# A change to a kernel

A Trainium2 kernel in raw Bass. Each change is traced through the code before it is run; then its result is given, and at the end why.

## The inputs

The reference program's inputs, by name, type and shape:

~~~text
dense_ctx: float32 [512, 16]
ids: int32 [512, 32]
tbl_0: float32 [1000, 128]
tbl_1: float32 [1250, 128]
tbl_2: float32 [1250, 128]
tbl_3: float32 [125000, 128]
tbl_4: float32 [12500, 128]
tbl_5: float32 [1000, 128]
tbl_6: float32 [12500, 128]
tbl_7: float32 [12500, 128]
tbl_8: float32 [12500, 128]
tbl_9: float32 [12500, 128]
tbl_10: float32 [1250, 128]
tbl_11: float32 [1000, 128]
tbl_12: float32 [1000, 128]
tbl_13: float32 [1000, 128]
tbl_14: float32 [1250, 128]
tbl_15: float32 [12500, 128]
tbl_16: float32 [1250, 128]
tbl_17: float32 [1250, 128]
tbl_18: float32 [1250, 128]
tbl_19: float32 [12500, 128]
tbl_20: float32 [12500, 128]
tbl_21: float32 [1000, 128]
tbl_22: float32 [1000, 128]
tbl_23: float32 [1000, 128]
tbl_24: float32 [1250, 128]
tbl_25: float32 [1250, 128]
tbl_26: float32 [1000, 128]
tbl_27: float32 [1000, 128]
tbl_28: float32 [1000, 128]
tbl_29: float32 [1250, 128]
tbl_30: float32 [1250, 128]
tbl_31: float32 [1250, 128]
W_top1: float32 [512, 512]
b_top1: float32 [512]
W_top2: float32 [512, 256]
b_top2: float32 [256]
W_top3: float32 [256, 1]
~~~

## The kernel

This version passes the check below.

~~~python
import concourse.bass as bass
from concourse import mybir
from contextlib import ExitStack
P = 128
B, F, D = 512, 32, 128
ROWS = [1000, 1250, 1250, 125000, 12500, 1000, 12500, 12500, 12500, 12500, 1250, 1000, 1000, 1000,
        1250, 12500, 1250, 1250, 1250, 12500, 12500, 1000, 1000, 1000, 1250, 1250, 1000, 1000,
        1000, 1250, 1250, 1250]
PICK = 13
PICKED = sorted(range(F), key=lambda f: (ROWS[f], f))[:PICK]
GATHERED = [f for f in range(F) if f not in PICKED]
SLOTS = GATHERED + PICKED
GF = len(GATHERED)
KR = [-(-ROWS[f] // P) for f in PICKED]
KRMAX = max(KR)
CHUNK0 = [sum(KR[:t]) for t in range(PICK + 1)]
STEPS = sorted(set(KR))
PIECE = 2
PIECES0 = KR[0] // PIECE
BY_ACT = [1 + t % 2 if t else 0 for t in range(PICK)]
ACT0 = [sum(BY_ACT[:t]) for t in range(PICK + 1)]
GRP, BLK = 64, 128
GROUPS, BLOCKS = B // GRP, B // BLK
TB, SUB = 4, 32
MORE = GF - 4 * TB
BANKS = 1 + BLK // SUB
NB = BLOCKS * BANKS
TILES = [TB if k % BANKS else MORE for k in range(NB)]
TILE0 = [sum(TILES[:k]) for k in range(NB + 1)]
TURNED = PICK - 1
TABLES_HELD, IDS_HELD, HOT, AWAY, ROWS_HELD = 3, 4, 12, 6, 8
CTX = 16
PAIR_K = 16
PC = F * PAIR_K // P
H1, H2 = 512, 256
N1, N2 = H1 // P, H2 // P
PARTS = [(0, 2), (2, 3), (3, 4)]
def build(nc, row_ids, pick_ids, tables, picked, context, w1, w2, small, y):
    f32, f32r, i32 = mybir.dt.float32, mybir.dt.float32r, mybir.dt.int32
    ALU = mybir.AluOpType
    ACT = mybir.ActivationFunctionType
    ctx = ExitStack()
    with ctx:
        def sb(name, shape, dt):
            return ctx.enter_context(nc.sbuf_tensor(name, shape, dt))
        def pb(name):
            return ctx.enter_context(nc.psum_tensor(name, [P, B], f32))
        def sem(name):
            return ctx.enter_context(nc.semaphore(name))
        ident = sb("ident", [P, P], f32)
        id_sb = sb("id_sb", [P, 2, TILE0[NB]], i32)
        row_no = sb("row_no", [P, TILE0[NB]], i32)
        rows = sb("rows", [P, ROWS_HELD, TB, D], f32)
        emb = sb("emb", [P, B, F], f32)
        own_row_i = sb("own_row_i", [P, len(STEPS), KRMAX], i32)
        own_row = sb("own_row", [P, len(STEPS), KRMAX], f32)
        less_row = sb("less_row", [P, len(STEPS), KRMAX], f32)
        pick_id_i = sb("pick_id_i", [PICK, B], i32)
        pick_id = sb("pick_id", [PICK, B], f32r)
        select = sb("select", [PICK, PICK], f32r)
        home = sb("home", [P, 2, 2 * F, BLK // 4], f32)
        table = home[:, :, :, :].rearrange("p i c g -> p (i c g)")[:, 0:TABLES_HELD * KRMAX * D].rearrange(
            "p (t n) -> p t n", t=TABLES_HELD)
        high = sb("high", [P, TABLES_HELD, KRMAX * D], f32r)
        low = sb("low", [P, TABLES_HELD, KRMAX * D], f32r)
        onehot = sb("onehot", [P, HOT, B], f32r)
        away = sb("away", [P, AWAY, B], mybir.dt.float16)
        dot_sb = home
        pairs = sb("pairs", [P, BLOCKS, 4, PC, BLK // 4], f32)
        w1_sb = sb("w1_sb", [P, PC, H1], f32)
        w2_sb = sb("w2_sb", [P, N1, H2], f32)
        small_sb = sb("small_sb", [P, N1 + 2 * N2], f32)
        h1 = sb("h1", [P, N1, B], f32)
        h2 = sb("h2", [P, N2, B], f32)
        y_row = sb("y_row", [1, B], f32)
        b1 = small_sb[:, 0:N1]
        b2 = small_sb[:, N1:N1 + N2]
        w3 = small_sb[:, N1 + N2:N1 + 2 * N2]
        turn_ps = [pb(f"turn_ps{i}") for i in range(2)]
        dot_ps = [[pb(f"dot_ps{i}{j}") for j in range(2)] for i in range(2)]
        pick_ps = [pb(f"pick_ps{i}") for i in range(2)]
        id_ps = [dot_ps[i % 2][i // 2] for i in range(IDS_HELD)]
        h1_ps = [[pick_ps[n // 2][:, 2 * BLK * (n % 2):2 * BLK * (n % 2 + 1)] for n in range(N1)],
                 [pick_ps[0][:, BLK * n:BLK * (n + 1)] for n in range(N1)],
                 [bank[:, 0:BLK] for bank in (turn_ps[0], turn_ps[1], dot_ps[0][0], dot_ps[0][1])]]
        h2_ps = [[pick_ps[1][:, 2 * BLK * n:2 * BLK * (n + 1)] for n in range(N2)],
                 [pick_ps[0][:, BLK * n:BLK * (n + 1)] for n in range(N2)],
                 [bank[:, 0:BLK] for bank in (dot_ps[1][0], dot_ps[1][1])]]
        y_ps = [pick_ps[1][0:1, 0:2 * BLK], pick_ps[1][0:1, 2 * BLK:3 * BLK], pick_ps[0][0:1, 2 * BLK:3 * BLK]]
        dot_out = [nc.dram_tensor(f"dot_out{r}", (4, F * (F + 1), BLK // 4), f32).ap() for r in range(BLOCKS)]
        row_ids_in = sem("row_ids_in")
        pick_ids_in = sem("pick_ids_in")
        piece_in = [sem(f"piece_in{j}") for j in range(PIECES0)]
        table_in = [sem(f"table_in{t}") for t in range(PICK)]
        context_in = sem("context_in")
        weights_in = sem("weights_in")
        rows_in = [sem(f"rows_in{i}") for i in range(ROWS_HELD)]
        stored = sem("stored")
        ident_ready = sem("ident_ready")
        own_rows_made = sem("own_rows_made")
        own_row_ready = sem("own_row_ready")
        less_row_ready = sem("less_row_ready")
        row_no_ready = sem("row_no_ready")
        pick_id_ready = sem("pick_id_ready")
        spread = sem("spread")
        high_ready = sem("high_ready")
        low_ready = sem("low_ready")
        onehot_dve = sem("onehot_dve")
        away_ready = sem("away_ready")
        onehot_act = sem("onehot_act")
        picked_done = sem("picked_done")
        pick_emb_ready = sem("pick_emb_ready")
        turned = sem("turned")
        emb_ready = sem("emb_ready")
        dots = sem("dots")
        dots_act = sem("dots_act")
        dots_dve = sem("dots_dve")
        dots_stored = [sem(f"dots_stored{r}") for r in range(BLOCKS)]
        pairs_in = [sem(f"pairs_in{r}") for r in range(BLOCKS)]
        h1_done = sem("h1_done")
        h1_act = sem("h1_act")
        h1_dve = sem("h1_dve")
        h2_done = sem("h2_done")
        h2_act = sem("h2_act")
        h2_dve = sem("h2_dve")
        y_done = sem("y_done")
        y_copied = sem("y_copied")
        def width(t):
            return KR[t] * D
        def parts_made(t):
            return PIECES0 + t
        def by_dve(t):
            return CHUNK0[t] - ACT0[t]
        def samples(part):
            r0, r1 = PARTS[part]
            return slice(BLK * r0, BLK * r1)
        def copy_dots(copy, grp, j):
            at = GRP // 4 * (grp % 2) + GRP // 8 * j
            return copy(dot_sb[:, grp // 2 % 2, :, at:at + GRP // 8],
                        dot_ps[grp % 2][j][:, :].rearrange("p (g c) -> p c g", c=2 * F))
        block = ctx.enter_context(nc.Block())
        @block.sync
        def _(sp):
            def table_load(t):
                if t >= TABLES_HELD:
                    sp.wait_ge(low_ready, parts_made(t - TABLES_HELD))
                sp.dma_start(table[:, t % TABLES_HELD, 0:width(t)],
                             picked[P * CHUNK0[t]:P * CHUNK0[t + 1], :].rearrange("(p k) d -> p (k d)", k=KR[t])
                             ).then_inc(table_in[t], 16)
            sp.dma_start(id_sb[:, :, :], row_ids).then_inc(row_ids_in, 16)
            sp.dma_start(pick_id_i[:, :], pick_ids).then_inc(pick_ids_in, 16)
            first = picked[0:P * KR[0], :].rearrange("(p k) d -> p (k d)", k=KR[0])
            n = PIECE * D
            for j in range(PIECES0):
                sp.dma_start(table[:, 0, n * j:n * (j + 1)], first[:, n * j:n * (j + 1)]).then_inc(piece_in[j], 16)
            for t in range(1, PICK):
                table_load(t)
            for r in range(BLOCKS):
                sp.dma_start(dot_out[r][:, F * F:F * F + CTX, :], context[r]).then_inc(context_in, 16)
            sp.dma_start(small_sb[:, :], small).then_inc(weights_in, 16)
            for c in (0, 2):
                sp.dma_start(w1_sb[:, c:c + 2, :], w1[:, c:c + 2, :]).then_inc(weights_in, 16)
            sp.dma_start(w2_sb[:, :, :], w2.rearrange("(c p) n -> p c n", p=P)).then_inc(weights_in, 16)
            sp.wait_ge(context_in, 16 * BLOCKS)
            for r in range(BLOCKS):
                sp.wait_ge(dots_act, 2 * r + 2)
                sp.wait_ge(dots_dve, 2 * r + 2)
                for s in range(4):
                    sp.dma_start(dot_out[r][s, 0:F * F, :].rearrange("(a j) g -> a j g", j=F),
                                 dot_sb[32 * s:32 * s + 32, r % 2, F * (s % 2):F * (s % 2) + F, :]
                                 ).then_inc(dots_stored[r], 16)
                sp.wait_ge(dots_stored[r], 64)
                skewed = dot_out[r].rearrange("s (a x) g -> a s x g", x=F + 1)
                for q in range(4):
                    sp.dma_start(pairs[32 * q:32 * q + 32, r, :, :, :].rearrange("a s c g -> a s (c g)"),
                                 skewed[:, :, 1 + PC * q:1 + PC * (q + 1), :].rearrange("a s c g -> a s (c g)")
                                 ).then_inc(pairs_in[r], 16)
            sp.wait_ge(y_copied, 2)
            sp.dma_start(y.rearrange("b o -> o b"), y_row[:, :]).then_inc(stored, 16)
            sp.wait_ge(stored, 16)
        @block.gpsimd
        def _(pool):
            for i, k in enumerate(STEPS):
                pool.iota(own_row_i[:, i, 0:k], [[1, k]], base=0, channel_multiplier=k).then_inc(own_rows_made, 1)
            pool.memset(ident[:, :], 0.0).then_inc(ident_ready, 1)
            pool.wait_ge(ident_ready, 1)
            pool.affine_select(out=ident[:, :], in_=ident[:, :], compare_op=ALU.not_equal, fill=1.0,
                               base=0, pattern=[[-1, P]], channel_multiplier=1).then_inc(ident_ready, 1)
            pool.wait_ge(row_no_ready, 1)
            for k in range(NB):
                if k >= ROWS_HELD:
                    pool.wait_ge(turned, k - ROWS_HELD + 1)
                for i in range(TILES[k]):
                    c = TILE0[k] + i
                    pool.indirect_dma_start(
                        rows[:, k % ROWS_HELD, i, :], None, tables,
                        bass.IndirectOffsetOnAxis(ap=row_no[:, c:c + 1], axis=0)
                    ).then_inc(rows_in[k % ROWS_HELD], 16)
        @block.vector
        def _(dve):
            def split_low(t, a, b):
                at = t % TABLES_HELD
                dve.tensor_tensor(low[:, at, a:b], table[:, at, a:b], high[:, at, a:b],
                                  ALU.subtract).then_inc(low_ready, 1)
            def make_onehots(t, k0, k1):
                i = STEPS.index(KR[t])
                for k in range(k0, k1):
                    c = CHUNK0[t] + k
                    if c >= HOT:
                        dve.wait_ge(picked_done, c - HOT + 1)
                    dve.tensor_scalar(onehot[:, c % HOT, :], id_ps[t % IDS_HELD][:, :], own_row[:, i, k:k + 1],
                                      None, ALU.is_equal).then_inc(onehot_dve, 1)
            def relu(out, sums, bias, n):
                return dve.tensor_scalar(out, sums, bias[:, n:n + 1], 0.0, ALU.add, ALU.max)
            def dots_out(grp):
                dve.wait_ge(dots, 2 * grp + 2)
                if grp >= 4:
                    dve.wait_ge(dots_stored[grp // 2 - 2], 64)
                copy_dots(dve.tensor_copy, grp, 1).then_inc(dots_dve, 1)
            dve.wait_ge(own_rows_made, len(STEPS))
            for i, k in enumerate(STEPS):
                dve.tensor_copy(own_row[:, i, 0:k], own_row_i[:, i, 0:k]).then_inc(own_row_ready, 1)
            dve.wait_ge(row_ids_in, 16)
            dve.tensor_tensor(row_no[:, :], id_sb[:, 0, :], id_sb[:, 1, :].bitcast(f32), ALU.add).then_inc(row_no_ready, 1)
            dve.wait_ge(own_row_ready, len(STEPS))
            for i, k in enumerate(STEPS):
                dve.tensor_scalar(less_row[:, i, 0:k], own_row[:, i, 0:k], -1.0, None, ALU.mult).then_inc(less_row_ready, 1)
            dve.wait_ge(spread, 1)
            for j in range(PIECES0):
                make_onehots(0, PIECE * j, min(PIECE * (j + 1), KR[0] - BY_ACT[0]))
                dve.wait_ge(high_ready, j + 1)
                split_low(0, PIECE * D * j, PIECE * D * (j + 1))
            for t in range(1, PICK):
                dve.wait_ge(high_ready, parts_made(t))
                if t >= TABLES_HELD:
                    dve.wait_ge(picked_done, CHUNK0[t - TABLES_HELD + 1])
                split_low(t, 0, width(t))
                dve.wait_ge(spread, t + 1)
                dve.wait_ge(away_ready, ACT0[t + 1])
                make_onehots(t, 0, KR[t] - BY_ACT[t])
            for grp in range(GROUPS - 2):
                dots_out(grp)
            dve.wait_ge(h1_done, 1)
            for n in (0, 1):
                last = relu(h1[:, n, samples(0)], h1_ps[0][n], b1, n)
            last.then_inc(h1_dve, 1)
            dots_out(GROUPS - 2)
            dve.wait_ge(h1_done, 3)
            for n in range(N1):
                last = relu(h1[:, n, samples(1)], h1_ps[1][n], b1, n)
            last.then_inc(h1_dve, 1)
            dots_out(GROUPS - 1)
            for n in (1, 3):
                dve.wait_ge(h1_done, 4 + n)
                relu(h1[:, n, samples(2)], h1_ps[2][n], b1, n).then_inc(h1_dve, 1)
            dve.wait_ge(h2_done, 4)
            relu(h2[:, 1, samples(2)], h2_ps[2][1], b2, 1).then_inc(h2_dve, 1)
        @block.scalar
        def _(act):
            def copy(out, in_):
                return act.activation(out, in_, ACT.Copy)
            def relu(out, sums, bias, n):
                return act.activation(out, sums, ACT.Relu, bias=bias[:, n:n + 1])
            def split_high(t):
                act.wait_ge(table_in[t], 16)
                if t >= TABLES_HELD:
                    act.wait_ge(picked_done, CHUNK0[t - TABLES_HELD + 1])
                at = t % TABLES_HELD
                copy(high[:, at, 0:width(t)], table[:, at, 0:width(t)]).then_inc(high_ready, 1)
            def make_away(t):
                i, first = STEPS.index(KR[t]), KR[t] - BY_ACT[t]
                act.wait_ge(spread, t + 1)
                for k in range(first, KR[t]):
                    m = ACT0[t] + k - first
                    if m >= AWAY:
                        act.wait_ge(onehot_act, m - AWAY + 1)
                    act.activation(away[:, m % AWAY, :], id_ps[t % IDS_HELD][:, :], ACT.Abs,
                                   bias=less_row[:, i, k:k + 1]).then_inc(away_ready, 1)
            def make_onehots(t):
                for m in range(ACT0[t], ACT0[t + 1]):
                    c = CHUNK0[t + 1] - ACT0[t + 1] + m
                    act.wait_ge(away_ready, m + 1)
                    if c >= HOT:
                        act.wait_ge(picked_done, c - HOT + 1)
                    act.activation(onehot[:, c % HOT, :], away[:, m % AWAY, :], ACT.Relu, bias=1.0, scale=-1.0
                                   ).then_inc(onehot_act, 1)
            def pick_out(t):
                act.wait_ge(picked_done, CHUNK0[t + 1])
                copy(emb[:, :, GF + t], pick_ps[t % 2][:, :]).then_inc(pick_emb_ready, 1)
            def emb_out(k):
                act.wait_ge(turned, k + 1)
                r, u = divmod(k, BANKS)
                if u == 0:
                    out = emb[:, BLK * r:BLK * (r + 1), 4 * TB:GF].rearrange("p b f -> p f b")
                    in_ = turn_ps[k % 2][:, 0:MORE * P].rearrange("p (f b) -> p f b", f=MORE)
                else:
                    b0 = BLK * r + SUB * (u - 1)
                    out = emb[:, b0:b0 + SUB, 0:4 * TB].rearrange("p b (i f) -> p i b f", i=TB)
                    in_ = turn_ps[k % 2][:, :].rearrange("p (i b f) -> p i b f", i=TB, f=4)
                copy(out, in_).then_inc(emb_ready, 1)
            def dots_out(grp):
                act.wait_ge(dots, 2 * grp + 1)
                if grp >= 4:
                    act.wait_ge(dots_stored[grp // 2 - 2], 64)
                copy_dots(copy, grp, 0).then_inc(dots_act, 1)
            act.wait_ge(ident_ready, 2)
            copy(select[:, :], ident[0:PICK, 0:PICK]).then_inc(pick_id_ready, 1)
            act.wait_ge(pick_ids_in, 16)
            copy(pick_id[:, :], pick_id_i[:, :]).then_inc(pick_id_ready, 1)
            for j in range(PIECES0):
                act.wait_ge(piece_in[j], 16)
                n = PIECE * D
                copy(high[:, 0, n * j:n * (j + 1)], table[:, 0, n * j:n * (j + 1)]).then_inc(high_ready, 1)
            act.wait_ge(less_row_ready, len(STEPS))
            make_away(1)
            split_high(1)
            make_away(2)
            split_high(2)
            for t in range(PICK):
                if t + 1 < PICK:
                    make_onehots(t + 1)
                pick_out(t)
                if t:
                    emb_out(t - 1)
                if t + 3 < PICK:
                    make_away(t + 3)
                    split_high(t + 3)
            emb_out(TURNED)
            dots_out(0)
            dots_out(1)
            emb_out(TURNED + 1)
            dots_out(2)
            dots_out(3)
            for k in range(TURNED + 2, NB - 5):
                emb_out(k)
            dots_out(4)
            dots_out(5)
            emb_out(NB - 5)
            emb_out(NB - 4)
            act.wait_ge(h1_done, 2)
            for n in (2, 3):
                last = relu(h1[:, n, samples(0)], h1_ps[0][n], b1, n)
            last.then_inc(h1_act, 1)
            emb_out(NB - 3)
            dots_out(6)
            emb_out(NB - 2)
            dots_out(7)
            emb_out(NB - 1)
            for part in (0, 1):
                act.wait_ge(h2_done, part + 1)
                for n in range(N2):
                    last = relu(h2[:, n, samples(part)], h2_ps[part][n], b2, n)
                last.then_inc(h2_act, 1)
            act.wait_ge(y_done, 1)
            copy(y_row[:, 0:3 * BLK].rearrange("p (r g s) -> p r s g", r=3, s=4),
                 pick_ps[1][0:1, 0:3 * BLK].rearrange("p (r s g) -> p r s g", r=3, s=4)).then_inc(y_copied, 1)
            for n in (0, 2):
                act.wait_ge(h1_done, 4 + n)
                relu(h1[:, n, samples(2)], h1_ps[2][n], b1, n).then_inc(h1_act, 1)
            act.wait_ge(h2_done, 3)
            relu(h2[:, 0, samples(2)], h2_ps[2][0], b2, 0).then_inc(h2_act, 1)
            act.wait_ge(y_done, 2)
            copy(y_row[:, 3 * BLK:B].rearrange("p (g s) -> p s g", s=4),
                 y_ps[2].rearrange("p (s g) -> p s g", s=4)).then_inc(y_copied, 1)
        @block.tensor
        def _(pe):
            def spread_ids(t):
                pe.matmul(id_ps[t % IDS_HELD][:, :], select[:, t:t + 1].broadcast_to([PICK, P]), pick_id[:, :],
                          start=True, stop=True).then_inc(spread, 1)
            def pick(t):
                if t >= 2:
                    pe.wait_ge(pick_emb_ready, t - 1)
                if t:
                    pe.wait_ge(low_ready, parts_made(t))
                at, out = t % TABLES_HELD, pick_ps[t % 2][:, :]
                own = KR[t] - BY_ACT[t]
                for k in range(KR[t]):
                    c = CHUNK0[t] + k
                    if t == 0 and k % PIECE == 0:
                        pe.wait_ge(low_ready, k // PIECE + 1)
                    if k < own:
                        pe.wait_ge(onehot_dve, by_dve(t) + k + 1)
                    else:
                        pe.wait_ge(onehot_act, ACT0[t] + k - own + 1)
                    pe.matmul(out, high[:, at, D * k:D * (k + 1)], onehot[:, c % HOT, :],
                              start=(k == 0), stop=False)
                    pe.matmul(out, low[:, at, D * k:D * (k + 1)], onehot[:, c % HOT, :],
                              start=False, stop=(k == KR[t] - 1)).then_inc(picked_done, 1)
            def turn(k):
                pe.wait_ge(rows_in[k % ROWS_HELD], 16 * sum(TILES[k % ROWS_HELD:k + 1:ROWS_HELD]))
                if k >= 2:
                    pe.wait_ge(emb_ready, k - 1)
                for i in range(TILES[k]):
                    last = pe.transpose(turn_ps[k % 2][:, i * P:(i + 1) * P], rows[:, k % ROWS_HELD, i, :], ident[:, :])
                last.then_inc(turned, 1)
            def dot(grp, j):
                r, half = divmod(2 * grp + j, BANKS - 1)
                pe.wait_ge(emb_ready, BANKS * r + half + 2)
                if grp >= 2:
                    if j == 0:
                        pe.wait_ge(dots_act, grp - 1)
                    else:
                        pe.wait_ge(dots_dve, grp - 1)
                for i in range(GRP // 4):
                    g, h = divmod(i, 2)
                    b = GRP * grp + GRP // 2 * j + 2 * i
                    e = emb[:, b:b + 2, :].rearrange("p b f -> p (b f)")
                    out = dot_ps[grp % 2][j][64 * h:64 * h + 64, 64 * g:64 * g + 64]
                    last = pe.matmul(out, e, e, start=True, stop=True, tile_position=(0, 64 * h))
                last.then_inc(dots, 1)
            def dot_group(grp):
                dot(grp, 0)
                dot(grp, 1)
            def sum1(part, n):
                r0, r1 = PARTS[part]
                for c in range(PC):
                    last = pe.matmul(h1_ps[part][n], w1_sb[:, c, n * P:(n + 1) * P], pairs[:, r0:r1, :, c, :],
                                     start=(c == 0), stop=(c == PC - 1))
                return last
            def sum2(part, n, c):
                return pe.matmul(h2_ps[part][n], w2_sb[:, c, n * P:(n + 1) * P], h1[:, c, samples(part)],
                                 start=(c == 0), stop=(c == N1 - 1))
            def sum3(part):
                for c in range(N2):
                    last = pe.matmul(y_ps[part], w3[:, c:c + 1], h2[:, c, samples(part)],
                                     start=(c == 0), stop=(c == N2 - 1))
                return last
            pe.wait_ge(ident_ready, 2)
            pe.wait_ge(pick_id_ready, 2)
            for t in range(IDS_HELD):
                spread_ids(t)
            for t in range(PICK):
                pick(t)
                if t + IDS_HELD < PICK:
                    spread_ids(t + IDS_HELD)
                if t:
                    turn(t - 1)
            pe.wait_ge(pick_emb_ready, PICK)
            turn(TURNED)
            dot_group(0)
            dot_group(1)
            turn(TURNED + 1)
            dot_group(2)
            dot_group(3)
            for k in range(TURNED + 2, NB - 5):
                turn(k)
            dot_group(4)
            dot_group(5)
            turn(NB - 5)
            turn(NB - 4)
            pe.wait_ge(weights_in, 64)
            pe.wait_ge(pairs_in[0], 64)
            pe.wait_ge(pairs_in[1], 64)
            sum1(0, 0)
            sum1(0, 1).then_inc(h1_done, 1)
            sum1(0, 2)
            sum1(0, 3).then_inc(h1_done, 1)
            turn(NB - 3)
            dot_group(6)
            turn(NB - 2)
            dot(7, 0)
            pe.wait_ge(h1_dve, 1)
            pe.wait_ge(h1_act, 1)
            pe.wait_ge(pairs_in[2], 64)
            for n in range(N1):
                last = sum1(1, n)
            last.then_inc(h1_done, 1)
            turn(NB - 1)
            dot(7, 1)
            for n in range(N2):
                for c in range(N1):
                    last = sum2(0, n, c)
            last.then_inc(h2_done, 1)
            pe.wait_ge(h1_dve, 2)
            for n in range(N2):
                for c in range(N1):
                    last = sum2(1, n, c)
            last.then_inc(h2_done, 1)
            pe.wait_ge(h2_act, 2)
            sum3(0)
            sum3(1).then_inc(y_done, 1)
            pe.wait_ge(pairs_in[3], 64)
            pe.wait_ge(emb_ready, NB)
            pe.wait_ge(dots_dve, GROUPS)
            pe.wait_ge(dots_act, GROUPS)
            for n in range(N1):
                sum1(2, n).then_inc(h1_done, 1)
            for c in range(N1):
                if c % 2:
                    pe.wait_ge(h1_dve, 3 + c // 2)
                else:
                    pe.wait_ge(h1_act, 2 + c // 2)
                for n in range(N2):
                    last = sum2(2, n, c)
                    if c == N1 - 1:
                        last.then_inc(h2_done, 1)
            pe.wait_ge(h2_act, 3)
            pe.wait_ge(h2_dve, 1)
            sum3(2).then_inc(y_done, 1)
def layout(inputs):
    import numpy as np
    ids = np.asarray(inputs["ids"])
    tbl = [np.asarray(inputs[f"tbl_{f}"]) for f in range(F)]
    start = np.cumsum([0] + [ROWS[f] for f in GATHERED])[:GF].astype(np.float32)
    def by_gather(a):
        tiles = []
        for r in range(BLOCKS):
            of = a[BLK * r:BLK * (r + 1)]
            tiles += [of[:, f] for f in range(4 * TB, GF)]
            tiles += [of[SUB * u:SUB * (u + 1), 4 * i:4 * i + 4].reshape(P) for u in range(BLK // SUB) for i in range(TB)]
        return np.stack(tiles, axis=1)
    starts = by_gather(np.broadcast_to(start, (B, GF)))
    row_ids = np.stack([by_gather(ids[:, GATHERED]), starts.view(ids.dtype)], axis=1)
    order = np.arange(B).reshape(BLOCKS, BLK // 4, 4).transpose(0, 2, 1).reshape(B)
    context = np.asarray(inputs["dense_ctx"])[order].T.reshape(CTX, BLOCKS, 4, BLK // 4).transpose(1, 2, 0, 3)
    w_top1 = np.asarray(inputs["W_top1"])
    place = np.zeros((F, F), np.int64)
    iu, ju = np.triu_indices(F, k=1)
    place[iu, ju] = place[ju, iu] = np.arange(len(iu))
    w1 = np.zeros((F, PAIR_K, H1), w_top1.dtype)
    for a in range(F - 1):
        for k in range(PAIR_K):
            i, j = divmod((F + 1) * a + k + 1, F)
            w1[a, k] = w_top1[place[SLOTS[i], SLOTS[j]]]
    w1[F - 1] = w_top1[len(iu):]
    small = np.concatenate([np.asarray(inputs["b_top1"]).reshape(N1, P).T,
                            np.asarray(inputs["b_top2"]).reshape(N2, P).T,
                            np.asarray(inputs["W_top3"]).reshape(N2, P).T], axis=1)
    return {
        "row_ids": np.ascontiguousarray(row_ids),
        "pick_ids": np.ascontiguousarray(ids[:, PICKED].T),
        "tables": np.concatenate([tbl[f] for f in GATHERED]),
        "picked": np.concatenate([np.pad(tbl[f], ((0, P * k - ROWS[f]), (0, 0))) for f, k in zip(PICKED, KR)]),
        "context": np.ascontiguousarray(context),
        "w1": np.ascontiguousarray(w1.reshape(F, 4, PC, H1).transpose(1, 0, 2, 3).reshape(P, PC, H1)),
        "w2": np.asarray(inputs["W_top2"]),
        "small": np.ascontiguousarray(small),
    }
def kernel(**inputs):
    import concourse.bacc as bacc
    from concourse.bass_utils import run_bass_kernel_spmd
    nc = bacc.Bacc("TRN2", target_bir_lowering=False, num_devices=1)
    arrays = layout(inputs)
    aps = [nc.dram_tensor(n, a.shape, mybir.dt.from_np(a.dtype), kind="ExternalInput").ap()
           for n, a in arrays.items()]
    y = nc.dram_tensor("y", (B, 1), mybir.dt.float32, kind="ExternalOutput").ap()
    build(nc, *aps, y)
    return run_bass_kernel_spmd(nc, [arrays], core_ids=[0]).results[0]["y"]
~~~

## The check

Each version is built for the chip and then run in the instruction-level simulator with its race detector on. The run must end, and the outputs must be finite and agree with the reference within bounds. A version can fail by a data race, a semaphore race, a deadlock, NaN or inf, wrong values, a read of memory that it has not written, or a refusal by the build. The simulator fills memory that was never written with NaN and refuses most reads of bytes that still belong to an earlier tile. The race detector takes semaphore waits and drains, with what follows from them, as order. Queue order serves between TensorE's matmuls and transposes, except in the row-tile case below; on another engine it does not order a compute instruction's write after an earlier compute instruction's read, whatever the distance. It also counts as data races, when nothing orders them, two engines on one PSUM bank and 32-partition quadrant, reads included; two matmuls from different row tiles of one tiling mode into one bank and quadrant; and two Pool instructions in which different Q7 cores both read or both write the same 16 partitions, the cores being counted from each operand's start partition. A wait on an engine's compute instruction covers its earlier compute instructions. Most reads of SBUF or PSUM bytes last written under another tensor's name are refused, padding included.

## Change 1, to the kernel above

~~~diff
--- before.py
+++ after.py
@@ -34,7 +34,11 @@
 PC = F * PAIR_K // P
 H1, H2 = 512, 256
 N1, N2 = H1 // P, H2 // P
-PARTS = [(0, 2), (2, 3), (3, 4)]
+PARTS = [4, 3, 1]
+GRP0 = [sum(PARTS[:i]) for i in range(len(PARTS) + 1)]
+PART_OF = [i for i, n in enumerate(PARTS) for _ in range(n)]
+SIZE = [GRP * n for n in PARTS]
+PAIRS0 = [PC * GRP * GRP0[i] for i in range(len(PARTS) + 1)]
 def build(nc, row_ids, pick_ids, tables, picked, context, w1, w2, small, y):
     f32, f32r, i32 = mybir.dt.float32, mybir.dt.float32r, mybir.dt.int32
     ALU = mybir.AluOpType
@@ -58,15 +62,16 @@
         pick_id_i = sb("pick_id_i", [PICK, B], i32)
         pick_id = sb("pick_id", [PICK, B], f32r)
         select = sb("select", [PICK, PICK], f32r)
-        home = sb("home", [P, 2, 2 * F, BLK // 4], f32)
-        table = home[:, :, :, :].rearrange("p i c g -> p (i c g)")[:, 0:TABLES_HELD * KRMAX * D].rearrange(
-            "p (t n) -> p t n", t=TABLES_HELD)
+        home = sb("home", [P, 2 * F * GRP], f32)
+        table = home[:, 0:TABLES_HELD * KRMAX * D].rearrange("p (t n) -> p t n", t=TABLES_HELD)
         high = sb("high", [P, TABLES_HELD, KRMAX * D], f32r)
         low = sb("low", [P, TABLES_HELD, KRMAX * D], f32r)
         onehot = sb("onehot", [P, HOT, B], f32r)
         away = sb("away", [P, AWAY, B], mybir.dt.float16)
-        dot_sb = home
-        pairs = sb("pairs", [P, BLOCKS, 4, PC, BLK // 4], f32)
+        at0 = [0, 0, F * SIZE[1] // 2]
+        dot_sb = [home[:, at0[i]:at0[i] + F * SIZE[i] // 2].rearrange("p (c g) -> p c g", c=2 * F) for i in range(3)]
+        all_pairs = sb("pairs", [P, PAIRS0[3]], f32)
+        pairs = [all_pairs[:, PAIRS0[i]:PAIRS0[i + 1]].rearrange("p (s c g) -> p s c g", s=4, c=PC) for i in range(3)]
         w1_sb = sb("w1_sb", [P, PC, H1], f32)
         w2_sb = sb("w2_sb", [P, N1, H2], f32)
         small_sb = sb("small_sb", [P, N1 + 2 * N2], f32)
@@ -80,14 +85,15 @@
         dot_ps = [[pb(f"dot_ps{i}{j}") for j in range(2)] for i in range(2)]
         pick_ps = [pb(f"pick_ps{i}") for i in range(2)]
         id_ps = [dot_ps[i % 2][i // 2] for i in range(IDS_HELD)]
-        h1_ps = [[pick_ps[n // 2][:, 2 * BLK * (n % 2):2 * BLK * (n % 2 + 1)] for n in range(N1)],
-                 [pick_ps[0][:, BLK * n:BLK * (n + 1)] for n in range(N1)],
-                 [bank[:, 0:BLK] for bank in (turn_ps[0], turn_ps[1], dot_ps[0][0], dot_ps[0][1])]]
-        h2_ps = [[pick_ps[1][:, 2 * BLK * n:2 * BLK * (n + 1)] for n in range(N2)],
-                 [pick_ps[0][:, BLK * n:BLK * (n + 1)] for n in range(N2)],
-                 [bank[:, 0:BLK] for bank in (dot_ps[1][0], dot_ps[1][1])]]
-        y_ps = [pick_ps[1][0:1, 0:2 * BLK], pick_ps[1][0:1, 2 * BLK:3 * BLK], pick_ps[0][0:1, 2 * BLK:3 * BLK]]
-        dot_out = [nc.dram_tensor(f"dot_out{r}", (4, F * (F + 1), BLK // 4), f32).ap() for r in range(BLOCKS)]
+        h1_ps = [[pick_ps[n // 2][:, SIZE[0] * (n % 2):SIZE[0] * (n % 2 + 1)] for n in range(N1)],
+                 [(pick_ps[1], turn_ps[0])[n // 2][:, SIZE[1] * (n % 2):SIZE[1] * (n % 2 + 1)] for n in range(N1)],
+                 [bank[:, 0:SIZE[2]] for bank in (turn_ps[1], dot_ps[0][0], dot_ps[0][1], turn_ps[0])]]
+        h2_ps = [[pick_ps[0][:, SIZE[0] * n:SIZE[0] * (n + 1)] for n in range(N2)],
+                 [pick_ps[0][:, SIZE[1] * n:SIZE[1] * (n + 1)] for n in range(N2)],
+                 [bank[:, 0:SIZE[2]] for bank in (dot_ps[1][0], dot_ps[1][1])]]
+        y_ps = [pick_ps[1][0:1, 0:SIZE[0]], pick_ps[1][0:1, SIZE[0]:SIZE[0] + SIZE[1]],
+                pick_ps[0][0:1, N2 * SIZE[1]:N2 * SIZE[1] + SIZE[2]]]
+        dot_out = [nc.dram_tensor(f"dot_out{i}", (4, F * (F + 1), SIZE[i] // 4), f32).ap() for i in range(3)]
         row_ids_in = sem("row_ids_in")
         pick_ids_in = sem("pick_ids_in")
         piece_in = [sem(f"piece_in{j}") for j in range(PIECES0)]
@@ -115,8 +121,8 @@
         dots = sem("dots")
         dots_act = sem("dots_act")
         dots_dve = sem("dots_dve")
-        dots_stored = [sem(f"dots_stored{r}") for r in range(BLOCKS)]
-        pairs_in = [sem(f"pairs_in{r}") for r in range(BLOCKS)]
+        dots_stored = [sem(f"dots_stored{i}") for i in range(3)]
+        pairs_in = [sem(f"pairs_in{i}") for i in range(3)]
         h1_done = sem("h1_done")
         h1_act = sem("h1_act")
         h1_dve = sem("h1_dve")
@@ -132,11 +138,11 @@
         def by_dve(t):
             return CHUNK0[t] - ACT0[t]
         def samples(part):
-            r0, r1 = PARTS[part]
-            return slice(BLK * r0, BLK * r1)
+            return slice(GRP * GRP0[part], GRP * GRP0[part + 1])
         def copy_dots(copy, grp, j):
-            at = GRP // 4 * (grp % 2) + GRP // 8 * j
-            return copy(dot_sb[:, grp // 2 % 2, :, at:at + GRP // 8],
+            part = PART_OF[grp]
+            at = GRP // 4 * (grp - GRP0[part]) + GRP // 8 * j
+            return copy(dot_sb[part][:, :, at:at + GRP // 8],
                         dot_ps[grp % 2][j][:, :].rearrange("p (g c) -> p c g", c=2 * F))
         block = ctx.enter_context(nc.Block())
         @block.sync
@@ -155,27 +161,29 @@
                 sp.dma_start(table[:, 0, n * j:n * (j + 1)], first[:, n * j:n * (j + 1)]).then_inc(piece_in[j], 16)
             for t in range(1, PICK):
                 table_load(t)
-            for r in range(BLOCKS):
-                sp.dma_start(dot_out[r][:, F * F:F * F + CTX, :], context[r]).then_inc(context_in, 16)
+            for i in range(3):
+                sp.dma_start(dot_out[i][:, F * F:F * F + CTX, :],
+                             context[CTX * GRP * GRP0[i]:CTX * GRP * GRP0[i + 1]].rearrange("(s k g) -> s k g", s=4, k=CTX)
+                             ).then_inc(context_in, 16)
             sp.dma_start(small_sb[:, :], small).then_inc(weights_in, 16)
             for c in (0, 2):
                 sp.dma_start(w1_sb[:, c:c + 2, :], w1[:, c:c + 2, :]).then_inc(weights_in, 16)
             sp.dma_start(w2_sb[:, :, :], w2.rearrange("(c p) n -> p c n", p=P)).then_inc(weights_in, 16)
-            sp.wait_ge(context_in, 16 * BLOCKS)
-            for r in range(BLOCKS):
-                sp.wait_ge(dots_act, 2 * r + 2)
-                sp.wait_ge(dots_dve, 2 * r + 2)
+            sp.wait_ge(context_in, 16 * 3)
+            for i in range(3):
+                sp.wait_ge(dots_act, GRP0[i + 1])
+                sp.wait_ge(dots_dve, GRP0[i + 1])
                 for s in range(4):
-                    sp.dma_start(dot_out[r][s, 0:F * F, :].rearrange("(a j) g -> a j g", j=F),
-                                 dot_sb[32 * s:32 * s + 32, r % 2, F * (s % 2):F * (s % 2) + F, :]
-                                 ).then_inc(dots_stored[r], 16)
-                sp.wait_ge(dots_stored[r], 64)
-                skewed = dot_out[r].rearrange("s (a x) g -> a s x g", x=F + 1)
+                    sp.dma_start(dot_out[i][s, 0:F * F, :].rearrange("(a j) g -> a j g", j=F),
+                                 dot_sb[i][32 * s:32 * s + 32, F * (s % 2):F * (s % 2) + F, :]
+                                 ).then_inc(dots_stored[i], 16)
+                sp.wait_ge(dots_stored[i], 64)
+                skewed = dot_out[i].rearrange("s (a x) g -> a s x g", x=F + 1)
                 for q in range(4):
-                    sp.dma_start(pairs[32 * q:32 * q + 32, r, :, :, :].rearrange("a s c g -> a s (c g)"),
+                    sp.dma_start(pairs[i][32 * q:32 * q + 32, :, :, :].rearrange("a s c g -> a s (c g)"),
                                  skewed[:, :, 1 + PC * q:1 + PC * (q + 1), :].rearrange("a s c g -> a s (c g)")
-                                 ).then_inc(pairs_in[r], 16)
-            sp.wait_ge(y_copied, 2)
+                                 ).then_inc(pairs_in[i], 16)
+            sp.wait_ge(y_copied, 3)
             sp.dma_start(y.rearrange("b o -> o b"), y_row[:, :]).then_inc(stored, 16)
             sp.wait_ge(stored, 16)
         @block.gpsimd
@@ -214,8 +222,8 @@
                 return dve.tensor_scalar(out, sums, bias[:, n:n + 1], 0.0, ALU.add, ALU.max)
             def dots_out(grp):
                 dve.wait_ge(dots, 2 * grp + 2)
-                if grp >= 4:
-                    dve.wait_ge(dots_stored[grp // 2 - 2], 64)
+                if PART_OF[grp]:
+                    dve.wait_ge(dots_stored[0], 64)
                 copy_dots(dve.tensor_copy, grp, 1).then_inc(dots_dve, 1)
             dve.wait_ge(own_rows_made, len(STEPS))
             for i, k in enumerate(STEPS):
@@ -245,13 +253,13 @@
                 last = relu(h1[:, n, samples(0)], h1_ps[0][n], b1, n)
             last.then_inc(h1_dve, 1)
             dots_out(GROUPS - 2)
+            dots_out(GROUPS - 1)
             dve.wait_ge(h1_done, 3)
-            for n in range(N1):
+            for n in (0, 1):
                 last = relu(h1[:, n, samples(1)], h1_ps[1][n], b1, n)
             last.then_inc(h1_dve, 1)
-            dots_out(GROUPS - 1)
             for n in (1, 3):
-                dve.wait_ge(h1_done, 4 + n)
+                dve.wait_ge(h1_done, 5 + n)
                 relu(h1[:, n, samples(2)], h1_ps[2][n], b1, n).then_inc(h1_dve, 1)
             dve.wait_ge(h2_done, 4)
             relu(h2[:, 1, samples(2)], h2_ps[2][1], b2, 1).then_inc(h2_dve, 1)
@@ -300,9 +308,13 @@
                 copy(out, in_).then_inc(emb_ready, 1)
             def dots_out(grp):
                 act.wait_ge(dots, 2 * grp + 1)
-                if grp >= 4:
-                    act.wait_ge(dots_stored[grp // 2 - 2], 64)
+                if PART_OF[grp]:
+                    act.wait_ge(dots_stored[0], 64)
                 copy_dots(copy, grp, 0).then_inc(dots_act, 1)
+            def y_out(part):
+                act.wait_ge(y_done, part + 1)
+                copy(y_row[:, samples(part)].rearrange("p (g s) -> p s g", s=4),
+                     y_ps[part].rearrange("p (s g) -> p s g", s=4)).then_inc(y_copied, 1)
             act.wait_ge(ident_ready, 2)
             copy(select[:, :], ident[0:PICK, 0:PICK]).then_inc(pick_id_ready, 1)
             act.wait_ge(pick_ids_in, 16)
@@ -345,23 +357,27 @@
             dots_out(6)
             emb_out(NB - 2)
             dots_out(7)
+            act.wait_ge(h2_done, 1)
+            for n in range(N2):
+                last = relu(h2[:, n, samples(0)], h2_ps[0][n], b2, n)
+            last.then_inc(h2_act, 1)
             emb_out(NB - 1)
-            for part in (0, 1):
-                act.wait_ge(h2_done, part + 1)
-                for n in range(N2):
-                    last = relu(h2[:, n, samples(part)], h2_ps[part][n], b2, n)
-                last.then_inc(h2_act, 1)
-            act.wait_ge(y_done, 1)
-            copy(y_row[:, 0:3 * BLK].rearrange("p (r g s) -> p r s g", r=3, s=4),
-                 pick_ps[1][0:1, 0:3 * BLK].rearrange("p (r s g) -> p r s g", r=3, s=4)).then_inc(y_copied, 1)
+            act.wait_ge(h1_done, 4)
+            for n in (2, 3):
+                last = relu(h1[:, n, samples(1)], h1_ps[1][n], b1, n)
+            last.then_inc(h1_act, 1)
+            act.wait_ge(h2_done, 2)
+            for n in range(N2):
+                last = relu(h2[:, n, samples(1)], h2_ps[1][n], b2, n)
+            last.then_inc(h2_act, 1)
+            y_out(0)
+            y_out(1)
             for n in (0, 2):
-                act.wait_ge(h1_done, 4 + n)
+                act.wait_ge(h1_done, 5 + n)
                 relu(h1[:, n, samples(2)], h1_ps[2][n], b1, n).then_inc(h1_act, 1)
             act.wait_ge(h2_done, 3)
             relu(h2[:, 0, samples(2)], h2_ps[2][0], b2, 0).then_inc(h2_act, 1)
-            act.wait_ge(y_done, 2)
-            copy(y_row[:, 3 * BLK:B].rearrange("p (g s) -> p s g", s=4),
-                 y_ps[2].rearrange("p (s g) -> p s g", s=4)).then_inc(y_copied, 1)
+            y_out(2)
         @block.tensor
         def _(pe):
             def spread_ids(t):
@@ -412,9 +428,8 @@
                 dot(grp, 0)
                 dot(grp, 1)
             def sum1(part, n):
-                r0, r1 = PARTS[part]
                 for c in range(PC):
-                    last = pe.matmul(h1_ps[part][n], w1_sb[:, c, n * P:(n + 1) * P], pairs[:, r0:r1, :, c, :],
+                    last = pe.matmul(h1_ps[part][n], w1_sb[:, c, n * P:(n + 1) * P], pairs[part][:, :, c, :],
                                      start=(c == 0), stop=(c == PC - 1))
                 return last
             def sum2(part, n, c):
@@ -450,7 +465,6 @@
             turn(NB - 4)
             pe.wait_ge(weights_in, 64)
             pe.wait_ge(pairs_in[0], 64)
-            pe.wait_ge(pairs_in[1], 64)
             sum1(0, 0)
             sum1(0, 1).then_inc(h1_done, 1)
             sum1(0, 2)
@@ -461,25 +475,28 @@
             dot(7, 0)
             pe.wait_ge(h1_dve, 1)
             pe.wait_ge(h1_act, 1)
-            pe.wait_ge(pairs_in[2], 64)
-            for n in range(N1):
-                last = sum1(1, n)
-            last.then_inc(h1_done, 1)
-            turn(NB - 1)
-            dot(7, 1)
             for n in range(N2):
                 for c in range(N1):
                     last = sum2(0, n, c)
             last.then_inc(h2_done, 1)
+            turn(NB - 1)
+            dot(7, 1)
+            pe.wait_ge(pairs_in[1], 64)
+            sum1(1, 0)
+            sum1(1, 1).then_inc(h1_done, 1)
+            sum1(1, 2)
+            sum1(1, 3).then_inc(h1_done, 1)
+            pe.wait_ge(h2_act, 1)
             pe.wait_ge(h1_dve, 2)
+            pe.wait_ge(h1_act, 2)
             for n in range(N2):
                 for c in range(N1):
                     last = sum2(1, n, c)
             last.then_inc(h2_done, 1)
+            sum3(0).then_inc(y_done, 1)
             pe.wait_ge(h2_act, 2)
-            sum3(0)
             sum3(1).then_inc(y_done, 1)
-            pe.wait_ge(pairs_in[3], 64)
+            pe.wait_ge(pairs_in[2], 64)
             pe.wait_ge(emb_ready, NB)
             pe.wait_ge(dots_dve, GROUPS)
             pe.wait_ge(dots_act, GROUPS)
@@ -489,7 +506,7 @@
                 if c % 2:
                     pe.wait_ge(h1_dve, 3 + c // 2)
                 else:
-                    pe.wait_ge(h1_act, 2 + c // 2)
+                    pe.wait_ge(h1_act, 3 + c // 2)
                 for n in range(N2):
                     last = sum2(2, n, c)
                     if c == N1 - 1:
@@ -511,8 +528,9 @@
         return np.stack(tiles, axis=1)
     starts = by_gather(np.broadcast_to(start, (B, GF)))
     row_ids = np.stack([by_gather(ids[:, GATHERED]), starts.view(ids.dtype)], axis=1)
-    order = np.arange(B).reshape(BLOCKS, BLK // 4, 4).transpose(0, 2, 1).reshape(B)
-    context = np.asarray(inputs["dense_ctx"])[order].T.reshape(CTX, BLOCKS, 4, BLK // 4).transpose(1, 2, 0, 3)
+    dense = np.asarray(inputs["dense_ctx"])
+    context = [dense[GRP * GRP0[i]:GRP * GRP0[i + 1]].reshape(SIZE[i] // 4, 4, CTX).transpose(1, 2, 0).reshape(-1)
+               for i in range(3)]
     w_top1 = np.asarray(inputs["W_top1"])
     place = np.zeros((F, F), np.int64)
     iu, ju = np.triu_indices(F, k=1)
@@ -531,7 +549,7 @@
         "pick_ids": np.ascontiguousarray(ids[:, PICKED].T),
         "tables": np.concatenate([tbl[f] for f in GATHERED]),
         "picked": np.concatenate([np.pad(tbl[f], ((0, P * k - ROWS[f]), (0, 0))) for f, k in zip(PICKED, KR)]),
-        "context": np.ascontiguousarray(context),
+        "context": np.concatenate(context),
         "w1": np.ascontiguousarray(w1.reshape(F, 4, PC, H1).transpose(1, 0, 2, 3).reshape(P, PC, H1)),
         "w2": np.asarray(inputs["W_top2"]),
         "small": np.ascontiguousarray(small),
~~~

### Trace

1. Hunks in order.
- Constants: `PARTS=[4,3,1]` in groups of 64; GRP0=[0,4,7,8], PART_OF=[0,0,0,0,1,1,1,2], SIZE=[256,192,64], and with PC=4, PAIRS0=[0,1024,1792,2048].
- SBUF: `home` becomes flat, `dot_sb` three views of it, `pairs` three views of one tensor.
- PSUM: `h1_ps`, `h2_ps` and `y_ps` are reassigned over pick_ps, turn_ps and dot_ps. `dot_out` is three DRAM tensors; dots_stored and pairs_in have three semaphores each.
- `samples`, `copy_dots` and the SP loops go by part; `y_copied` is awaited at 3.
- DVE: both last dots_out come before part 1's relu, which takes n 0,1 only; part 2 waits `5 + n`.
- ACT: h2 relu of part 0 moves before emb_out(19); h1 relu n 2,3 of part 1 and `y_out` are new.
- PE: sum2(0) moves before turn(19), sum1(1) after dot(7,1), and sum3(0) before the wait on h2_act 2.
- layout: flat context in part order.

2. Does the new SBUF layout fit and keep lifetimes? `home` is 2*32*64=4096 words, as before (2*64*32). KRMAX is 10, so table needs 3840. The dot_sb views are 0:4096, 0:3072 and 3072:4096. Parts 1 and 2 are disjoint; both lie over part 0, and `if PART_OF[grp]:` leads to a wait on dots_stored[0] at 64, which is the full count of four DMAs. Columns: grp 3, j=1 gives at=56, ending at 64; grp 6 gives 40, ending at 48 of 48; grp 7 gives 0 and 8 of 16. Table bytes are reused from grp 0 on, after PE has waited for every low_ready and pick_emb_ready 13. That order holds through `dots`.

3. Is the sample order right? dot takes b = 64*grp+32j+4g+2h, so a partition quadrant s is the sample modulo 4 and the column is the relative sample over 4. Context is `reshape(SIZE[i] // 4, 4, CTX).transpose(1, 2, 0)`, i.e. (s, k, g), matching `"(s k g) -> s k g"`. Slices are 4096, 3072 and 1024 long, 8192 in all. The skewed read at a=31 covers 1024..1039, which the context fills; at a=30 it ends at 1006. Every row read has been written. `pairs[part][:, :, c, :]` has 4*SIZE/4 columns in (s, g) order, and y_out turns (s g) into (g s).

4. Semaphore counts. h1_done: part 0 gives 1,2; part 1 gives 3,4; part 2 gives 5 to 8, matching `5 + n`. h1_act: 1, 2, then 3 and 4, matching `3 + c // 2`. h1_dve: 1, 2, 3, 4. h2_done: 1, 2, 3, 4. h2_act: 1, 2, 3. y_done: 1, 2, 3; y_copied 3. context_in 48 is three full DMAs. Nothing is off by one.

5. Can it deadlock? NB is 20. PE: sum1(0), turn(17), dot_group(6), turn(18), dot(7,0) waiting emb_ready 19, sum2(0), turn(19) waiting 18, dot(7,1) waiting 20. ACT: relu h1, emb_out(17), dots_out(6), emb_out(18), dots_out(7), wait h2_done 1, emb_out(19). sum2(0) needs only h1_dve 1 and h1_act 1, both already reachable, so h2_done 1 arrives and emb_out(19) follows turn(19). SP's part 1 needs seven groups from each of dots_act and dots_dve; DVE's dots_out(6) needs only dots 14. DVE's dots_out(7) needs dot(7,1), which precedes sum1(1) on PE. ACT's y_out(0) needs sum3(0), which needs h2_act 1, h1_dve 2 and h1_act 2, all given earlier. The chain ends.

6. Banks for part 1. sum1(1,0..1) write pick_ps[1], whose earlier reader (ACT relu n 2,3) is covered by `pe.wait_ge(h1_act, 1)`. sum1(1,2..3) write turn_ps[0]; its last reader, emb_out(18), is covered by emb_ready 19 in dot(7,0). While DVE reads pick_ps[1] after h1_done 3, PE writes turn_ps[0]. sum2(0) writes pick_ps[0] after h1_dve 1. sum2(1) writes pick_ps[0] after h2_act 1.

7. Banks for y. sum3(0) writes pick_ps[1][0:1, 0:256] after h1_dve 2, so DVE has left that bank; ACT's concurrent h2 relu reads pick_ps[0]. Then comes sum3(1), into `pick_ps[1][0:1, SIZE[0]:SIZE[0] + SIZE[1]]`, columns 256:448. What keeps ACT out of pick_ps[1] meanwhile? PE order: `sum3(0).then_inc(y_done, 1)`, `pe.wait_ge(h2_act, 2)`, sum3(1) with y_done 2. ACT order: relu h2 part 1 raising h2_act to 2, then y_out(0) with `act.wait_ge(y_done, part + 1)`, i.e. 1. That value is already reached by sum3(0). So once h2_act is 2, PE starts sum3(1) into pick_ps[1], partition 0, while ACT's y_out(0) reads pick_ps[1], partition 0, columns 0:256. No wait runs from y_out(0) to sum3(1): PE does not wait on y_copied. None runs from sum3(1) to y_out(0): only y_out(1) waits for y_done 2.

8. Do disjoint columns excuse that? The Trainium skill's PSUM page states that two engines on one bank and 32-partition quadrant at once collide, disjoint columns included, with TensorE write against ScalarE read among the measured pairs. The race detector counts the same. The old order had one y_done raised after both sum3(0) and sum3(1), and ACT read only then; the change removed that closure.

9. Remaining banks. Part 2: turn_ps[1] after emb_ready 20; dot_ps[0][0] and [0][1] after dots_act 8 and dots_dve 8; turn_ps[0] after h1_act 2. Its h2 goes to dot_ps[1], free likewise. sum3(2) writes pick_ps[0] 384:448 after h2_act 3, following the h2 part 1 relu. ACT's y_out(1) stays in pick_ps[1], where PE writes no more. These are clean.

10. Weighing: shapes, counts, space and progress hold, and values would come out finite and right if the bank were shared safely. The unordered pair y_out(0) against sum3(1) on pick_ps[1], quadrant 0, exists on every schedule, since no semaphore chain links them. The forecast is a data race, a PSUM bank conflict between ACT and PE.

Verdict before the run: it fails with a data race (chance of passing: 4 in 100).

### Result

The version failed with a data race.

~~~text
PsumBankConflict: PSUM bank conflict (core 0): Activation READ(pick_ps1) and the earlier PE WRITE(pick_ps1) both use PSUM bank 7, partitions 0-31, and nothing orders them: the earlier instruction is PE instruction #613 and engine Activation is only synchronized with PE instructions through #611.
Prior Instruction I-1733 :  PE Matmult out=[dt.float32@pick_ps1_set+256:[[512, 1], [1, 192]]] in=[dt.float32@h2_set+768:[[1024, 128], [1, 192]], dt.float32@small_sb_set+7:[[8, 128], [1, 1]]] start_tensor_calc=False stop_tensor_calc=True tile_size=(128, 32) tile_position=(0, 0)  update:S[y_done]++1
Current Instruction I-895 : ACT Activation wait:S[y_done]>=1 out=[dt.float32@y_row_set:[[512, 1], [1, 4], [4, 64]]] in=[dt.float32@pick_ps1_set:[[512, 1], [1, 256]], 0, 1, 0] func=ActivationFunctionType.Copy  update:S[y_copied]++1
~~~

## Trying a fix

Step 7 found it: PE instruction #613 is sum3(1), writing pick_ps1 from column 256, and Activation READ(pick_ps1) is y_out(0), released at y_done 1, so synchronized only through #611. sum3(1) needs a wait for y_copied 1; delaying y_out(0) instead would lose part 0's early copy.

~~~diff
--- before.py
+++ after.py
@@ -496,4 +496,5 @@
             sum3(0).then_inc(y_done, 1)
             pe.wait_ge(h2_act, 2)
+            pe.wait_ge(y_copied, 1)
             sum3(1).then_inc(y_done, 1)
             pe.wait_ge(pairs_in[2], 64)
~~~

y_copied reaches 1 only when y_out(0) has finished reading bank 7, so sum3(1) comes after it; y_out(1) already waits for y_done 2. The new risk is a cycle, but y_out(0) needs only h2_done 2 and y_done 1, both raised by PE before the new wait. Later y_copied increments follow sum3(1), and SP's count stays 3. Part 2's banks are covered by waits, so a second, hidden fault is unlikely. Chance of passing: 94 in 100.

The patched version passed the check.

The run confirms that the added wait orders `y_out(0)` before `sum3(1)` and that neither a deadlock nor a second fault follows; the patched version was not run on a chip. It is a cure. It gives up the overlap of `y_out(0)` with `sum3(1)` but keeps the separate early `sum3(0)`. Moving `y_out(0)` ahead of ACT's part 1 `h2` relu would also serve, since `h2_act` 2 would then cover it.

## Why change 1 failed

The PSUM page of the Trainium skill gives the rule, and the check counts the same: two engines may not be in one bank and 32-partition quadrant at once, disjoint columns included. In the passing kernel `sum3(0)` carried no increment and `sum3(1).then_inc(y_done, 1)` came last, so ACT read only after both sums.

A chip could give wrong results too: the skill page reports an error status and mostly wrong read data when such accesses overlap. This pair was not run on a chip.

The trace in hindsight. The forecast was right, and steps 7 and 8 decided it. The recounted numbers hold: 4096 words of `home`, `h1_done` 5 to 8, `emb_ready` 19 and 20, columns 256:448 and 384:448. Step 5 leaves out some waits: for one, DVE's `dots_out(6)` also waits for `dots_stored[0]` at 64, which SP's stores of groups 0 to 3 raise. The conclusion of that step stands. The failing run stops at this conflict. The patched version, with the same layout, the same counts and one more wait on PE, supports steps 2 to 6 and 9 as far as the check reaches.

To carry over. When one completion increment covering two matmul groups in a PSUM bank is split so that results are read earlier, check whether the first reader can still be in that bank and quadrant while TensorE writes the second group, even at other columns.
